# A change to a kernel

A Trainium2 kernel in raw Bass for eight cores. Each change is traced through the code before it is run; then its result is given, and at the end why.

## The inputs

From the reference program:

~~~python
kernel_name = 'mk_seq_preln_d1_jaxref_1024_941ef7'
def setup_inputs(seed: int = 0):
    np.random.seed(seed)
    _w = jnp.asarray
    def _L0_attn_setup():
        import jax, jax.numpy as jnp
        import numpy as np
        INF_APPROX = 1e+30
        ROTARY_BASE = 10000.0
        D_HEAD = 128
        def _rope(x, base=ROTARY_BASE):
            _, length, _, width = x.shape
            half = width // 2
            positions = jnp.arange(length, dtype=x.dtype)
            dims = jnp.arange(half, dtype=x.dtype)
            ang_freqs = jnp.power(base, -dims / half)
            radians = positions[:, None] * ang_freqs[None, :]
            cos = jnp.cos(radians)[None, :, None, :]
            sin = jnp.sin(radians)[None, :, None, :]
            even, odd = jnp.split(x, 2, axis=-1)
            return jnp.concatenate([even * cos - odd * sin, even * sin + odd * cos], axis=-1)
        key = jax.random.key(seed)
        k1, k2, k3, k4, k5 = jax.random.split(key, 5)
        B, T, M, H, D = (2, 4096, 1024, 8, 128)
        n_layer = 24
        x = jax.random.normal(k1, (B, T, M), dtype=jnp.float32)
        std_qkv = M ** (-0.5)
        std_o = (M * 2 * n_layer) ** (-0.5)
        w_aq = jnp.zeros((M, H, D), dtype=jnp.float32)
        w_ak = std_qkv * jax.random.normal(k3, (M, H, D), dtype=jnp.float32)
        w_av = std_qkv * jax.random.normal(k4, (M, H, D), dtype=jnp.float32)
        w_ao = std_o * jax.random.normal(k5, (H, D, M), dtype=jnp.float32)
        return {'x': x, 'w_aq': w_aq, 'w_ak': w_ak, 'w_av': w_av, 'w_ao': w_ao}
    _L0_attn_in = _L0_attn_setup()
    def _L0_ffn_setup():
        import jax, jax.numpy as jnp
        import numpy as np
        D, H, E, K, S = (1024, 2048, 8, 2, 1)
        B, L = (4, 2048)
        key = jax.random.key(seed)
        ks = jax.random.split(key, 9)
        std = 0.02
        return {'x': jax.random.normal(ks[0], (B, L, D), dtype=jnp.float32), 'router_w': jax.random.normal(ks[1], (E, D), dtype=jnp.float32) * std, 'experts_bias': jnp.zeros((E,), dtype=jnp.float32), 'w1': jax.random.normal(ks[2], (E, D, H), dtype=jnp.float32) * std, 'w3': jax.random.normal(ks[3], (E, D, H), dtype=jnp.float32) * std, 'w2': jax.random.normal(ks[4], (E, H, D), dtype=jnp.float32) * std, 'sw1': jax.random.normal(ks[5], (S, D, H), dtype=jnp.float32) * std, 'sw3': jax.random.normal(ks[6], (S, D, H), dtype=jnp.float32) * std, 'sw2': jax.random.normal(ks[7], (S, H, D), dtype=jnp.float32) * std}
    _L0_ffn_in = _L0_ffn_setup()
    _d = {
        "L0_attn_x": _L0_attn_in["x"],
        "L0_attn_w_aq": _L0_attn_in["w_aq"],
        "L0_attn_w_ak": _L0_attn_in["w_ak"],
        "L0_attn_w_av": _L0_attn_in["w_av"],
        "L0_attn_w_ao": _L0_attn_in["w_ao"],
        "L0_ffn_router_w": _L0_ffn_in["router_w"],
        "L0_ffn_experts_bias": _L0_ffn_in["experts_bias"],
        "L0_ffn_w1": _L0_ffn_in["w1"],
        "L0_ffn_w3": _L0_ffn_in["w3"],
        "L0_ffn_w2": _L0_ffn_in["w2"],
        "L0_ffn_sw1": _L0_ffn_in["sw1"],
        "L0_ffn_sw3": _L0_ffn_in["sw3"],
        "L0_ffn_sw2": _L0_ffn_in["sw2"],
    }
    _x0 = _d["L0_attn_x"]
    _d["L0_attn_x"] = jax.random.normal(jax.random.fold_in(jax.random.key(seed), 1), (8, 2048, 1024), dtype=_x0.dtype)
    del _x0
    return _d
~~~

## The kernel

This version passes the check below. Parts that the changes do not touch are left out, as marked.

~~~python
import numpy as np
import ml_dtypes
import concourse.bass as bass
import concourse.mybir as mybir
from concourse.bass_utils import run_bass_kernel_spmd
from contextlib import ExitStack
F32 = mybir.dt.float32
BF16 = mybir.dt.bfloat16
I32 = mybir.dt.int32
AF = mybir.ActivationFunctionType
ALU = mybir.AluOpType
AX = mybir.AxisListType
T = 2048
DM = 1024
NH = 8
DH = 128
NE = 8
HF = 2048
KC = DM // 128
NTT = T // 128
NB = 39
NSH = NTT
NBLK = NSH + NB
NEG = -1e30
EPS = 1e-5
VP = 130
XR = 10
SKIP = 8192
def host_consts():
# ... lines 30 to 37 left out
    ident = np.eye(128)
    tri = np.where(r[:, None] > r[None, :], NEG, 0.0)
    rot = np.zeros((128, 128))
    rot[r[:64], r[:64] + 64] = -1.0
    rot[r[:64] + 64, r[:64]] = 1.0
    before = np.where(r[:, None] < r[None, :], 1.0, 0.0)
    cb = np.concatenate([ident, tri, rot.T, before, np.ones((128, 128))], 1).astype(ml_dtypes.bfloat16)
    row = np.concatenate([8.0 - np.arange(8), 128.0 * np.arange(16), np.arange(NB)])
    cf = np.concatenate([np.tile(row, (128, 1)), np.arange(2)[None, :] * 128 + r[:, None],
                         np.arange(8)[None, :] * 128 + r[:, None], np.full((128, 1), -0.5),
                         np.full((128, 1), 0.5)], 1).astype(np.float32)
    ci = (np.arange(NTT)[None, :] * 128 + r[:, None]).astype(np.int32)
    tb0 = np.zeros((NB * 128, 2), dtype=np.int32)
    tb0[:, 0] = T + np.tile(r, NB)
    return {"c_csn": csn, "c_b": np.ascontiguousarray(cb), "c_f": np.ascontiguousarray(cf),
            "c_i": np.ascontiguousarray(ci), "c_tb": tb0,
            "c_zf": np.zeros((128, DM), dtype=np.float32),
            "c_zb": np.zeros((128, DM), dtype=ml_dtypes.bfloat16)}
NCF = 8 + 16 + NB + 2 + 8 + 2
def build_nc():
    nc = bass.Bass("TRN2", target_bir_lowering=False)
    def inp(name, shape, dt):
        return nc.dram_tensor(name, shape, dt, kind="ExternalInput").ap()
    x_d = inp("x", [T, DM], F32)
    wq_d = inp("wq", [128, 8192], F32)
    wk_d = inp("wk", [128, 8192], F32)
    wv_d = inp("wv", [128, 8192], F32)
    wo_d = inp("wo", [128, 8192], F32)
    rw_d = inp("rw", [128, 64], F32)
    eb_d = inp("eb", [NE], F32)
    w13_d = inp("w13", [(NE + 1) * 2 * 128, 16384], F32)
    w2_d = inp("w2", [(NE + 1) * 8 * 128, 2048], F32)
    csn_d = inp("c_csn", [128, 2 * T], F32)
    cb_d = inp("c_b", [128, 640], BF16)
    cf_d = inp("c_f", [128, NCF], F32)
    ci_d = inp("c_i", [128, NTT], I32)
    tb0_d = inp("c_tb", [NB * 128, 2], I32)
    zf_d = inp("c_zf", [128, DM], F32)
    zb_d = inp("c_zb", [128, DM], BF16)
    out_d = nc.dram_tensor("out", [T + 128, DM], F32, kind="ExternalOutput").ap()
    w13b_d = nc.dram_tensor("w13b", [(NE - 1) * 2 * 128, 16384], BF16).ap()
    xn2_d = nc.dram_tensor("xn2", [T + 128, DM], BF16).ap()
    tb_d = nc.dram_tensor("tb", [NB * 128, 2], I32).ap()
    def sb(name, n, dt=BF16):
        return nc.alloc_sbuf_tensor(name, [128, n], dt)
    w13 = sb("w13s", 32768)
    w2v = sb("w2v", NTT * NH * VP)
    ot = sb("ot", 8 * T)
    wvo = sb("wvo", 8192)
    al = sb("al", 21504)
    xr_t = sb("xr", 3 * DM, F32)
    xn_t = sb("xn", 2 * DM)
    cb = sb("cb", 640)
    cf = sb("cf", NCF, F32)
    rwT = sb("rwT", 64)
    bias_rep = sb("bias_rep", 8, F32)
    stat = sb("stat", 4 * 12, F32)
    mv = sb("mv", 4 * 2, F32)
    lnp = sb("lnp", 4 * 3, F32)
    mxs = sb("mxs", 8, F32)
    negm = sb("negm", 2, F32)
    rl = sb("rl", 8, F32)
    lg = sb("lg", 128, F32)
    ci = sb("ci", NTT, I32)
    wvo_f = wvo[:, :].bitcast(F32)
    wvo_i = wvo[:, :].bitcast(I32)
    r_c, r_oh1, r_oh2 = (wvo_f[:, i * 128:(i + 1) * 128] for i in range(3))
    r_m = wvo_f[:, 384:480]
    r_e = wvo_f[:, 480:512]
    r_b = wvo_f[:, 512:512 + NB * 3]
    r_sel = wvo[:, 1280:1408]
    slot_i = wvo_i[:, 704:736]
    pk = wvo_i[:, 736:800]
    idx13 = wvo_i[:, 800:800 + NB * 2]
    idx2 = wvo_i[:, 960:960 + NB * 8]
    tbl = wvo_i[:, 1280:1280 + NB * 2]
    identb, trimask, rotm = cb[:, 0:128], cb[:, 128:256], cb[:, 256:384]
    beforem, onesm = cb[:, 384:512], cb[:, 512:640]
    w8 = cf[:, 0:8]
    thr = cf[:, 8:24]
    iob = cf[:, 24:24 + NB]
    pcol13 = cf[:, 24 + NB:26 + NB]
    pcol2 = cf[:, 26 + NB:34 + NB]
    mhalf = cf[:, 34 + NB:35 + NB]
    phalf = cf[:, 35 + NB:36 + NB]
    wq_s = w13[:, 0:8192]
    wk_s = w13[:, 8192:16384]
    xnT = w13[:, 16384:32768]
    va = w2v[:, :].rearrange("p (t h c) -> p t h c", t=NTT, h=NH)
    w2_s = w2v[:, 0:16384]
    def qk_s(h, which):
        o = (h % 2) * 4096 + which * 2048
        return al[:, o:o + 2048]
# ... lines 131 to 133 left out
    qb = [al[:, 14336 + i * 512:14336 + (i + 1) * 512] for i in range(2)]
    sq = [al[:, 15360 + i * 512:15360 + (i + 1) * 512] for i in range(2)]
    obf = [al[:, 16384 + i * 512:16384 + (i + 1) * 512] for i in range(2)]
    alf = al[:, :].bitcast(F32)
    t1a = [alf[:, 8704 + i * 512:8704 + (i + 1) * 512] for i in range(2)]
    t1b = [alf[:, 9728 + i * 512:9728 + (i + 1) * 512] for i in range(2)]
    xn2T = [al[:, i * 1024:(i + 1) * 1024] for i in range(XR)]
    eo = [al[:, 10240 + i * 512:10240 + (i + 1) * 512] for i in range(4)]
    eoT = [al[:, 12288 + i * 2048:12288 + (i + 1) * 2048] for i in range(2)]
    slu = [al[:, 16384 + i * 512:16384 + (i + 1) * 512] for i in range(2)]
    yt = [alf[:, 8704 + i * 1024:8704 + (i + 1) * 1024] for i in range(2)]
    xr = [xr_t[:, i * DM:(i + 1) * DM] for i in range(3)]
    xn = [xn_t[:, i * DM:(i + 1) * DM] for i in range(2)]
    otf = ot[:, :].bitcast(F32)
    xl = [otf[:, i * DM:(i + 1) * DM] for i in range(8)]
    def xs_of(g):
        return xl[g % 8] if g < NTT else xr[g % 3]
    xrb = xr_t[:, :].bitcast(BF16)
    xgT = [xrb[:, i * 1024:(i + 1) * 1024] for i in range(2)]
    yt3 = yt + [xr[2]]
    def yt_of(n):
        return yt[n % 2] if n < NSH else yt3[(n - NSH) % 3]
    def yt_free(n):
        return n - 1 if n < NSH + 2 else n - 2
    ps = [nc.alloc_psum_tensor(f"ps{i}", [128, 512], F32).ap() for i in range(8)]
    psb = [p[:, :].bitcast(BF16) for p in ps]
    stack = ExitStack()
    nc._ch_stack = stack
    def sem(name):
        return stack.enter_context(nc.semaphore(name))
    ld_c = sem("ld_c")
    ld_ci = sem("ld_ci")
    ld_xl = [sem(f"ld_xl{i}") for i in range(8)]
    ld_w = [sem(f"ld_w{i}") for i in range(3)]
    ld_wo = sem("ld_wo")
    ld_tab = sem("ld_tab")
    ld_x = [sem(f"ld_x{i}") for i in range(3)]
    init_d = sem("init_d")
    st_x2 = [sem(f"st_x2{i}") for i in range(3)]
    st_xn = [sem(f"st_xn{i}") for i in range(2)]
    precast = sem("precast")
    ls13 = [sem(f"ls13_{i}") for i in range(4)]
    ls2 = [sem(f"ls2_{i}") for i in range(8)]
    l13 = [sem(f"l13_{i}") for i in range(2)]
    st_w = [sem(f"st_w{i}") for i in range(2)]
    cp_w = sem("cp_w")
    l2 = [sem(f"l2_{i}") for i in range(8)]
    ld_xg = [sem(f"ld_xg{i}") for i in range(2)]
    acc_y = sem("acc_y")
    sc_tb = sem("sc_tb")
    ld_tb = sem("ld_tb")
    vone = sem("vone")
    ln_st = sem("ln_st")
    ln_ag = sem("ln_ag")
    ln_pl = sem("ln_pl")
    xn_act = sem("xn_act")
    ln_tp = sem("ln_tp")
    ln_te = sem("ln_te")
    v_pe = sem("v_pe")
    v_evd = sem("v_evd")
    v_eva = sem("v_eva")
    pj_pe = sem("pj_pe")
    rp_qb = sem("rp_qb")
    rp_rot = sem("rp_rot")
    rp_cos = sem("rp_cos")
    rp_sin = sem("rp_sin")
    rp_out = sem("rp_out")
    sq_pl = sem("sq_pl")
    nm_pe = sem("nm_pe")
    mx_dve = sem("mx_dve")
    ng_pl = sem("ng_pl")
    sc_pe = sem("sc_pe")
    ex_act = sem("ex_act")
    pv_pe = sem("pv_pe")
    rl_dve = sem("rl_dve")
    o_ev = sem("o_ev")
    ot_pe = sem("ot_pe")
    ot_ev = sem("ot_ev")
    wo_pe = sem("wo_pe")
    x2_dve = sem("x2_dve")
    lg_pe = sem("lg_pe")
    lg_ev = sem("lg_ev")
    rt = sem("rt")
    rt_act = sem("rt_act")
    rt_pe = sem("rt_pe")
    a_pe = sem("a_pe")
    si_act = sem("si_act")
    eo_dve = sem("eo_dve")
    tp_pe = sem("tp_pe")
    te_dve = sem("te_dve")
    w2f_pe = sem("w2f_pe")
    y_act = sem("y_act")
    y_dve = sem("y_dve")
    xt_pe = sem("xt_pe")
    xt_act = sem("xt_act")
    RT_SEL = 15
    RT_SLOT = 37
    RT_IDX = 54
    def steps(h):
        s = 0
        for qc in range(4):
            for kt in range(4 * qc + 4):
                yield s, qc, kt
                s += 1
    QSTART = (0, 4, 12, 24)
    def sp_prog(e):
        e.dma_start(out=cb[:, :], in_=cb_d).then_inc(ld_c, 16)
        e.dma_start(out=cf[:, :], in_=cf_d).then_inc(ld_c, 16)
        for tt in range(NTT):
            if tt >= 8:
                e.wait_ge(xn_act, tt - 7)
            e.dma_start(out=xl[tt % 8], in_=x_d[tt * 128:(tt + 1) * 128, :]).then_inc(ld_xl[tt % 8], 16)
        e.dma_start(out=ci[:, :], in_=ci_d).then_inc(ld_ci, 16)
        e.dma_start(out=bias_rep[:, :],
                    in_=eb_d.rearrange("(a b) -> a b", a=1).broadcast_to([128, 8])).then_inc(ld_ci, 16)
        for g in range(NTT, NTT + 3):
            e.dma_start(out=xr[g % 3], in_=x_d[(g - 16) * 128:(g - 15) * 128, :]).then_inc(ld_x[g % 3], 16)
        e.dma_start(out=tb_d, in_=tb0_d).then_inc(init_d, 16)
        e.dma_start(out=xn2_d[T:T + 128, :], in_=zb_d).then_inc(init_d, 16)
        e.dma_start(out=out_d[T:T + 128, :], in_=zf_d).then_inc(init_d, 16)
        for tt in range(NTT):
            g = NTT + tt
            e.wait_ge(x2_dve, 2 * tt + 2)
            e.dma_start(out=out_d[tt * 128:(tt + 1) * 128, :], in_=xr[g % 3]).then_inc(st_x2[g % 3], 16)
            e.wait_ge(xn_act, g + 1)
            e.dma_start(out=xn2_d[tt * 128:(tt + 1) * 128, :], in_=xn[tt % 2]).then_inc(st_xn[tt % 2], 16)
            if tt + 3 < NTT:
                e.wait_ge(st_x2[g % 3], 16 * (tt // 3 + 1))
                e.dma_start(out=xr[g % 3], in_=x_d[(tt + 3) * 128:(tt + 4) * 128, :]).then_inc(ld_x[g % 3], 16)
        e.wait_ge(sc_tb, 16 * 32)
        e.dma_start(out=tbl[:, :].rearrange("p (b c) -> p b c", c=2),
                    in_=tb_d.rearrange("(b p) c -> p b c", p=128)).then_inc(ld_tb, 16)
        for i in range(3):
            e.wait_ge(st_x2[i], 16 * len(range((i - 16) % 3, 16, 3)))
        e.wait_ge(init_d, 48)
        e.wait_ge(acc_y, 16 * NBLK)
    def pool_ln(e, g):
        p = lnp[:, (g % 4) * 3:(g % 4) * 3 + 3]
        m = mv[:, (g % 4) * 2:(g % 4) * 2 + 2]
        e.wait_ge(ln_ag, g + 1)
        if g >= 4:
            e.wait_ge(xn_act, g - 3)
        e.tensor_scalar_add(p[:, 0:1], m[:, 1:2], EPS).then_inc(ln_pl, 1)
        e.wait_ge(ln_pl, 3 * g + 1)
        e.tensor_tensor(p[:, 1:2], p[:, 0:1], mhalf, ALU.pow).then_inc(ln_pl, 1)
        e.wait_ge(ln_pl, 3 * g + 2)
        e.tensor_scalar(p[:, 2:3], m[:, 0:1], p[:, 1:2], -1.0, ALU.mult, ALU.mult).then_inc(ln_pl, 1)
    def pool_rope(e, r):
        h, which, ts = r // 8, (r % 8) // 4, r % 4
        dst = qk_s(h, which)[:, ts * 512:(ts + 1) * 512]
        e.wait_ge(rp_cos, r + 1)
        e.wait_ge(rp_sin, r + 1)
        e.tensor_add(dst, t1a[r % 2], t1b[r % 2]).then_inc(rp_out, 1)
        e.wait_ge(rp_out, r + 1)
        if r >= 2:
            e.wait_ge(nm_pe, r - 1)
        e.tensor_mul(sq[r % 2], dst, dst).then_inc(sq_pl, 1)
    def pool_bound(e, h):
        nm = negm[:, h % 2:h % 2 + 1]
        e.wait_ge(mx_dve, 2 * h + 2)
        if h >= 2:
            e.wait_ge(ex_act, 40 * (h - 1))
        e.tensor_mul(mxs[:, 2:3], mxs[:, 0:1], mxs[:, 1:2]).then_inc(ng_pl, 1)
        e.wait_ge(ng_pl, 4 * h + 1)
        e.tensor_scalar_add(mxs[:, 3:4], mxs[:, 2:3], 1e-30).then_inc(ng_pl, 1)
        e.wait_ge(ng_pl, 4 * h + 2)
        e.tensor_tensor(mxs[:, 4:5], mxs[:, 3:4], phalf, ALU.pow).then_inc(ng_pl, 1)
        e.wait_ge(ng_pl, 4 * h + 3)
        e.tensor_scalar_mul(nm, mxs[:, 4:5], -1.02 / DH).then_inc(ng_pl, 1)
    def pool_precast(e, i):
        e.dma_start(out=w13b_d[(i - 4) * 64:(i - 3) * 64, :], in_=w13_d[i * 64:(i + 1) * 64, :],
                    max_dma_last_dim=8192).then_inc(precast, 16)
    def pool_acc(e, lim, n):
        e.wait_ge(y_act, n + 1)
        e.wait_ge(y_dve, n + 1)
        if n > 0:
            e.wait_ge(acc_y, 16 * n)
        if n < NSH:
            g = NTT + n
            e.wait_ge(st_x2[g % 3], 16 * (n // 3 + 1))
            e.dma_start(out=out_d[n * 128:(n + 1) * 128, :], in_=yt_of(n),
                        accum_op=ALU.add).then_inc(acc_y, 16)
        else:
            b = n - NSH
            if b == 0:
                e.wait_ge(init_d, 48)
            e.indirect_dma_start(out=out_d, out_offset=bass.IndirectOffsetOnAxis(ap=tbl[:, 2 * b:2 * b + 1], axis=0),
                                 in_=yt_of(n), in_offset=None, bounds_check=lim, oob_is_err=True,
                                 compute_op=ALU.add).then_inc(acc_y, 16)
    def pool_g13(e, lim, b, k):
        e.wait_ge(a_pe, 4 * (NSH + b - 1) + 2 * k + 2)
        e.indirect_dma_start(out=w13[:, k * 16384:(k + 1) * 16384], out_offset=None, in_=w13b_d,
                             in_offset=bass.IndirectOffsetOnAxis(ap=idx13[:, 2 * b + k:2 * b + k + 1], axis=0),
                             bounds_check=lim, oob_is_err=False).then_inc(l13[k], 16)
    def pool_stage(e, c):
        e.wait_ge(wo_pe, 32)
        e.dma_start(out=ot[:, c * 8192:(c + 1) * 8192], in_=w13_d[0:128, c * 8192:(c + 1) * 8192],
                    max_dma_last_dim=8192).then_inc(st_w[c], 16)
    def pool_w2first(e, j):
        e.wait_ge(w2f_pe, 8 * (NSH - 1) + j + 1)
        e.dma_start(out=w2_s[:, j * 2048:(j + 1) * 2048],
                    in_=w2_d[j * 128:(j + 1) * 128, :]).then_inc(l2[j], 16)
    def pool_g2(e, lim, b, j):
        e.wait_ge(w2f_pe, 8 * (NSH + b - 1) + j + 1)
        e.indirect_dma_start(out=w2_s[:, j * 2048:(j + 1) * 2048], out_offset=None, in_=w2_d[0:NE * 1024, :],
                             in_offset=bass.IndirectOffsetOnAxis(ap=idx2[:, 8 * b + j:8 * b + j + 1], axis=0),
                             bounds_check=lim, oob_is_err=False).then_inc(l2[j], 16)
    def pool_xg(e, lim, b):
        if b >= 2:
            e.wait_ge(xt_pe, b - 1)
        e.indirect_dma_start(out=xn[b % 2], out_offset=None, in_=xn2_d,
                             in_offset=bass.IndirectOffsetOnAxis(ap=tbl[:, 2 * b:2 * b + 1], axis=0),
                             bounds_check=lim, oob_is_err=True).then_inc(ld_xg[b % 2], 16)
    def pool_prog(e):
        limt = e.to_reg(T + 127)
        lims = e.to_reg(NB * 128 - 1)
        lim13 = e.to_reg((NE - 1) * 256 - 1)
        lim2 = e.to_reg(NE * 1024 - 1)
        e.dma_start(out=wvo[:, :], in_=wv_d, max_dma_last_dim=8192).then_inc(ld_w[0], 16)
        e.dma_start(out=wq_s, in_=wq_d, max_dma_last_dim=8192).then_inc(ld_w[1], 16)
        e.dma_start(out=wk_s, in_=wk_d, max_dma_last_dim=8192).then_inc(ld_w[2], 16)
        e.dma_start(out=al[:, 8192:12288], in_=csn_d, max_dma_last_dim=8192).then_inc(ld_tab, 16)
        e.dma_start(out=rwT[:, :], in_=rw_d).then_inc(ld_tab, 16)
        e.memset(va[:, :, :, 128:129], 1.0).then_inc(vone, 1)
        e.wait_ge(ld_c, 32)
        npc = 4
        for g in range(NTT):
            pool_ln(e, g)
            if g in (7, 11, 15):
                pool_precast(e, npc)
                npc += 1
        for r in range(64):
# ... lines 366 to 371 left out
            if r == 7:
                e.wait_ge(v_pe, 32)
                e.dma_start(out=wvo[:, :], in_=wo_d, max_dma_last_dim=8192).then_inc(ld_wo, 16)
        e.wait_ge(pj_pe, 64)
        for c in range(4):
            i = NE * 2 + c // 2
            e.dma_start(out=w13[:, c * 8192:(c + 1) * 8192],
                        in_=w13_d[i * 128:(i + 1) * 128, (c % 2) * 8192:(c % 2 + 1) * 8192],
                        max_dma_last_dim=8192).then_inc(ls13[c], 16)
        e.wait_ge(pv_pe, 320)
        for j in range(8):
            i = NE * 8 + j
            e.dma_start(out=w2_s[:, j * 2048:(j + 1) * 2048],
                        in_=w2_d[i * 128:(i + 1) * 128, :]).then_inc(ls2[j], 16)
        pool_ln(e, 16)
        pool_ln(e, 17)
        for n in range(NSH):
            if 2 * n + 2 < NTT:
                pool_ln(e, 16 + 2 * n + 2)
            if n >= 1:
                pool_acc(e, limt, n - 1)
            if 2 * n + 3 < NTT:
                pool_ln(e, 16 + 2 * n + 3)
            if npc < NE * 4:
                pool_precast(e, npc)
                npc += 1
            if n == 10:
                e.wait_ge(init_d, 48)
                e.wait_ge(rt, RT_SLOT)
            if 10 <= n < 14:
                for i in range(8 * (n - 10), 8 * (n - 9)):
                    e.indirect_dma_start(
                        out=tb_d, out_offset=bass.IndirectOffsetOnAxis(ap=slot_i[:, i:i + 1], axis=0),
                        in_=pk[:, 2 * i:2 * i + 2], in_offset=None,
                        bounds_check=lims, oob_is_err=True).then_inc(sc_tb, 16)
            if n == 14:
                e.wait_ge(ld_tb, 16)
                e.wait_ge(st_xn[0], 128)
                e.wait_ge(st_xn[1], 128)
                e.wait_ge(ln_tp, 32)
                pool_xg(e, limt, 0)
                pool_xg(e, limt, 1)
            if n in (9, 11):
                pool_stage(e, (n - 9) // 2)
            if n == NSH - 1:
                for c in (2, 3):
                    e.wait_ge(a_pe, 4 * n + c + 1)
                    e.dma_start(out=w13[:, c * 8192:(c + 1) * 8192],
                                in_=w13_d[128:256, (c % 2) * 8192:(c % 2 + 1) * 8192],
                                max_dma_last_dim=8192).then_inc(l13[1], 16)
        for n in range(NSH, NBLK):
            b = n - NSH
            e.wait_ge(a_pe, 4 * n + 1)
            if b > 1:
                pool_g2(e, lim2, b - 1, 6)
                pool_g2(e, lim2, b - 1, 7)
            if b == 0:
                for j in range(8):
                    pool_w2first(e, j)
                e.wait_ge(rt, RT_IDX)
                e.wait_ge(precast, 16 * 28)
            if b + 1 < NB:
                pool_g13(e, lim13, b + 1, 0)
            if b > 0:
                for j in range(3):
                    pool_g2(e, lim2, b, j)
            pool_acc(e, limt, n - 1)
            e.wait_ge(a_pe, 4 * n + 3)
            if b + 2 < NB:
                pool_xg(e, limt, b + 2)
            if b > 0:
                for j in range(3, 6):
                    pool_g2(e, lim2, b, j)
            if b + 1 < NB:
                pool_g13(e, lim13, b + 1, 1)
        pool_g2(e, lim2, NB - 1, 6)
        pool_g2(e, lim2, NB - 1, 7)
        pool_acc(e, limt, NBLK - 1)
    def pe_proj(e, r, k0, k1):
        h, which, ts = r // 8, (r % 8) // 4, r % 4
        w = wq_s if which == 0 else wk_s
        if k0 == 0:
            if r >= 2:
                e.wait_ge(rp_cos, r - 1)
                e.wait_ge(rp_qb, r - 1)
            else:
                e.wait_ge(v_evd, 16)
                e.wait_ge(v_eva, 16)
                e.wait_ge(ln_te, 16)
            e.wait_ge(ld_w[1 + which], 16)
        for kc in range(k0, k1):
            mm = e.matmul(ps[r % 2], w[:, kc * 1024 + h * 128:kc * 1024 + (h + 1) * 128],
                          xnT[:, kc * T + ts * 512:kc * T + ts * 512 + 512], start=kc == 0, stop=kc == KC - 1)
            if kc == KC - 1:
                mm.then_inc(pj_pe, 1)
    def pe_rot(e, r, n_ot):
        e.wait_ge(rp_qb, r + 1)
        if r > 0:
            e.wait_ge(rp_sin, r)
        if n_ot > 0:
            e.wait_ge(ot_ev, n_ot)
        e.matmul(ps[2], rotm, qb[r % 2], start=True, stop=True).then_inc(rp_rot, 1)
    def pe_nrm(e, r):
        e.wait_ge(sq_pl, r + 1)
        if r % 4 == 0 and r > 0:
            e.wait_ge(mx_dve, r // 4)
        e.matmul(ps[3], onesm, sq[r % 2], start=r % 4 == 0, stop=r % 4 == 3).then_inc(nm_pe, 1)
# ... lines 479 to 505 left out
    def pe_ot(e, i, n_rot):
        e.wait_ge(o_ev, 2 * i + 2)
        e.wait_ge(rp_sin, n_rot)
        if i > 0:
            e.wait_ge(ot_ev, i)
        for q in range(4):
            mm = e.transpose(psb[2][:, q * 128:(q + 1) * 128], obf[i % 2][:, q * 128:(q + 1) * 128], identb)
        mm.then_inc(ot_pe, 1)
    def pe_wo(e, tt, n_c):
        if tt > 0:
            e.wait_ge(x2_dve, 2 * tt)
        if n_c > 0:
            e.wait_ge(y_act, n_c)
            e.wait_ge(y_dve, n_c)
        for hf in range(2):
            for h in range(NH):
                mm = e.matmul(ps[6 + hf], ot[:, h * T + tt * 128:h * T + (tt + 1) * 128],
                              wvo[:, h * 1024 + hf * 512:h * 1024 + (hf + 1) * 512], start=h == 0, stop=h == NH - 1)
            mm.then_inc(wo_pe, 1)
    def pe_lnt(e, g, bank):
        e.wait_ge(xn_act, g + 1)
        for kc in range(KC):
            mm = e.transpose(psb[bank][:, kc * 128:(kc + 1) * 128], xn[g % 2][:, kc * 128:(kc + 1) * 128], identb)
        mm.then_inc(ln_tp, 1)
    def pe_lt(e, tt):
        if tt > 0:
            e.wait_ge(ln_te, 16 + tt)
            e.wait_ge(lg_ev, tt)
        pe_lnt(e, 16 + tt, 3)
    def pe_lg(e, tt):
        e.wait_ge(ln_te, 16 + tt + 1)
        for kc in range(KC):
            mm = e.matmul(ps[3][:, 0:8], xn2T[tt % XR][:, kc * 128:(kc + 1) * 128], rwT[:, kc * 8:(kc + 1) * 8],
                          start=kc == 0, stop=kc == KC - 1)
        mm.then_inc(lg_pe, 1)
    def pe_a(e, n, c):
        cc = 4 * n + c
        if cc >= 2:
            e.wait_ge(si_act, cc - 1)
            e.wait_ge(eo_dve, cc - 1)
        if n < NSH:
            e.wait_ge(ls13[c], 16)
            e.wait_ge(ln_te, 16 + n + 1)
            xs = xn2T[n % XR]
        else:
            b = n - NSH
            if c >= 2:
                e.wait_ge(l13[1], 16 * (b + 2))
            elif b > 0:
                e.wait_ge(l13[0], 16 * b)
            else:
                e.wait_ge(cp_w, 4 * c + 4)
            e.wait_ge(xt_act, b + 1)
            xs = xgT[b % 2]
        for kc in range(KC):
            w = c * 8192 + kc * 1024
            e.matmul(ps[cc % 2], xs[:, kc * 128:(kc + 1) * 128], w13[:, w:w + 512], start=kc == 0, stop=kc == KC - 1)
            mm = e.matmul(ps[4 + cc % 2], xs[:, kc * 128:(kc + 1) * 128], w13[:, w + 512:w + 1024],
                          start=kc == 0, stop=kc == KC - 1)
        mm.then_inc(a_pe, 1)
    def pe_t(e, n, c):
        cc = 4 * n + c
        e.wait_ge(eo_dve, cc + 1)
        if cc > 0:
            e.wait_ge(te_dve, cc)
        for q in range(4):
            mm = e.transpose(psb[2][:, q * 128:(q + 1) * 128], eo[cc % 4][:, q * 128:(q + 1) * 128], identb)
        mm.then_inc(tp_pe, 1)
    def pe_c(e, n, n_wo):
        e.wait_ge(te_dve, 4 * n + 4)
        e.wait_ge(x2_dve, 2 * n_wo)
        if n > 0:
            e.wait_ge(y_act, n)
            e.wait_ge(y_dve, n)
        for hc in range(16):
            if hc % 2 == 0:
                if n < NSH:
                    e.wait_ge(ls2[hc // 2], 16)
                else:
                    e.wait_ge(l2[hc // 2], 16 * (n - NSH + 1))
            for hf in range(2):
                w = hc * 1024 + hf * 512
                mm = e.matmul(ps[6 + hf], eoT[n % 2][:, hc * 128:(hc + 1) * 128], w2_s[:, w:w + 512],
                              start=hc == 0, stop=hc == 15)
            if hc % 2 == 1:
                mm.then_inc(w2f_pe, 1)
    def pe_xt(e, b):
        e.wait_ge(ld_xg[b % 2], 16 * (b // 2 + 1))
        if b > 0:
            e.wait_ge(xt_act, b)
        for kc in range(KC):
            mm = e.transpose(psb[3][:, kc * 128:(kc + 1) * 128], xn[b % 2][:, kc * 128:(kc + 1) * 128], identb)
        mm.then_inc(xt_pe, 1)
    def pe_rank(e):
        sel3 = r_sel[:, :].rearrange("p (t x) -> p t x", x=8)
        e.wait_ge(rt, RT_SEL)
        e.matmul(ps[3][:, 0:128], beforem, r_sel[:, :], start=True, stop=False, skip_group_check=True)
        for tt in range(NTT - 1):
            m = NTT - 1 - tt
            e.matmul(ps[3][:, (tt + 1) * 8:128], onesm, sel3[:, tt:tt + 1, :].broadcast_to([128, m, 8]),
                     start=False, stop=False, skip_group_check=True)
        for tt in range(NTT):
            mm = e.matmul(ps[3][:, 128:136], onesm, r_sel[:, tt * 8:(tt + 1) * 8], start=False,
                          stop=tt == NTT - 1, skip_group_check=True)
        mm.then_inc(rt_pe, 1)
    def pe_prog(e):
        e.wait_ge(ld_c, 32)
        for tt in range(NTT + 1):
            if tt < NTT:
                if tt >= 2:
                    e.wait_ge(ln_te, tt - 1)
                pe_lnt(e, tt, 2 + tt % 2)
            if tt > 0:
                v = tt - 1
                e.wait_ge(ln_te, v + 1)
                e.wait_ge(ld_w[0], 16)
                if v >= 2:
                    e.wait_ge(v_evd, v - 1)
                    e.wait_ge(v_eva, v - 1)
                for hf in range(2):
                    for kc in range(KC):
# ... lines 627 to 673 left out
        for n in range(NBLK):
# ... lines 675 to 687 left out
            pe_t(e, n, 0)
            if NSH - 1 <= n < NBLK - 1:
                pe_xt(e, n + 1 - NSH)
            if n == 9:
                pe_rank(e)
# ... lines 693 to 705 left out
    def dve_stats(e, g):
        st = stat[:, (g % 4) * 12:(g % 4) * 12 + 12]
        if g < NTT:
            e.wait_ge(ld_xl[g % 8], 16 * (g // 8 + 1))
        else:
            e.wait_ge(x2_dve, 2 * (g - NTT) + 2)
        if g >= 4:
            e.wait_ge(ln_pl, 3 * (g - 3))
        e.bn_stats(st[:, 0:6], xs_of(g)[:, 0:512]).then_inc(ln_st, 1)
        e.bn_stats(st[:, 6:12], xs_of(g)[:, 512:1024]).then_inc(ln_st, 1)
        e.wait_ge(ln_st, 2 * g + 2)
        e.bn_aggr(mv[:, (g % 4) * 2:(g % 4) * 2 + 2], st).then_inc(ln_ag, 1)
    def dve_cos(e, r):
        e.wait_ge(rp_qb, r + 1)
        if r == 0:
            e.wait_ge(ld_tab, 32)
        if r >= 2:
            e.wait_ge(rp_out, r - 1)
        ts = r % 4
        e.tensor_mul(t1a[r % 2], ps[r % 2], cs_s[:, ts * 512:(ts + 1) * 512]).then_inc(rp_cos, 1)
    def dve_sin(e, r):
        ts = r % 4
        e.wait_ge(rp_rot, r + 1)
        if r >= 2:
            e.wait_ge(rp_out, r - 1)
        e.tensor_mul(t1b[r % 2], ps[2], sn_s[:, ts * 512:(ts + 1) * 512]).then_inc(rp_sin, 1)
    def dve_mx(e, r):
        q = r // 4
        e.wait_ge(nm_pe, r + 1)
        if q >= 2:
            e.wait_ge(ng_pl, 4 * (q // 2))
        e.reduce_max(mxs[:, q % 2:q % 2 + 1], ps[3], axis=AX.X).then_inc(mx_dve, 1)
    def dve_oev(e, i):
        h, qc = i // 4, i % 4
        e.wait_ge(pv_pe, 40 * h + QSTART[qc] + 4 * qc + 4)
        if i >= 2:
            e.wait_ge(ot_pe, i - 1)
        for k in range(2):
            o3 = ps[6 + k].rearrange("p (a c) -> p a c", a=2)
            r2 = rl[:, (i % 2) * 4 + 2 * k:(i % 2) * 4 + 2 * k + 2].rearrange("p (a c) -> p a c", c=1)
            e.reciprocal(r2, o3[:, :, 128:129]).then_inc(rl_dve, 1)
            e.wait_ge(rl_dve, 2 * i + k + 1)
            e.tensor_mul(obf[i % 2][:, k * 256:(k + 1) * 256].rearrange("p (a c) -> p a c", a=2), o3[:, :, 0:128],
                         r2.broadcast_to([128, 2, 128])).then_inc(o_ev, 1)
    def dve_otev(e, i):
        h, qc = i // 4, i % 4
        e.wait_ge(ot_pe, i + 1)
        e.tensor_copy(ot[:, h * T + qc * 512:h * T + (qc + 1) * 512], psb[2][:, 0:512]).then_inc(ot_ev, 1)
    def dve_x2(e, tt):
        g = NTT + tt
        e.wait_ge(ld_x[g % 3], 16 * (tt // 3 + 1))
        for hf in range(2):
            e.wait_ge(wo_pe, 2 * tt + hf + 1)
            xs = xr[g % 3][:, hf * 512:(hf + 1) * 512]
            e.tensor_add(xs, xs, ps[6 + hf]).then_inc(x2_dve, 1)
        dve_stats(e, g)
    def dve_lg(e, tt):
        e.wait_ge(lg_pe, tt + 1)
        e.tensor_add(lg[:, tt * 8:(tt + 1) * 8], ps[3][:, 0:8], bias_rep[:, :]).then_inc(lg_ev, 1)
    def dve_mul(e, n, c):
        cc = 4 * n + c
        e.wait_ge(a_pe, cc + 1)
        e.wait_ge(si_act, cc + 1)
        if cc >= 4:
            e.wait_ge(tp_pe, cc - 3)
        e.tensor_mul(eo[cc % 4], ps[4 + cc % 2], slu[cc % 2]).then_inc(eo_dve, 1)
    def dve_tev(e, n, c):
        cc = 4 * n + c
        e.wait_ge(tp_pe, cc + 1)
        if n >= 2:
            e.wait_ge(w2f_pe, 8 * (n - 1))
        e.tensor_copy(eoT[n % 2][:, c * 512:(c + 1) * 512], psb[2][:, 0:512]).then_inc(te_dve, 1)
    def dve_y(e, n):
        e.wait_ge(w2f_pe, 8 * n + 8)
        if n >= 2:
            e.wait_ge(acc_y, 16 * yt_free(n))
        if n < NSH:
            e.tensor_copy(yt_of(n)[:, 512:1024], ps[7]).then_inc(y_dve, 1)
        else:
            b = n - NSH
            e.wait_ge(ld_tb, 16)
            e.tensor_scalar_mul(yt_of(n)[:, 512:1024], ps[7],
                                tbl[:, 2 * b + 1:2 * b + 2].bitcast(F32)).then_inc(y_dve, 1)
    def r3(t, a=0):
        return t[:, a:a + 128].rearrange("p (t x) -> p t x", x=8)
    def rm(i):
        return r_m[:, i * 16:(i + 1) * 16]
    def bc8(t):
        return t.rearrange("p (t o) -> p t o", o=1).broadcast_to([128, 16, 8])
    def bce(t):
        return t.rearrange("p (o x) -> p o x", o=1).broadcast_to([128, 16, 8])
    def dve_route_top(e, rnd, k):
        src = lg if rnd == 0 else r_oh2
        if rnd == 0:
            e.wait_ge(lg_ev, 16)
        else:
            e.wait_ge(rt, k)
        e.tensor_reduce(rm(rnd), r3(src), AX.X, ALU.max).then_inc(rt, 1)
        e.wait_ge(rt, k + 1)
        e.tensor_tensor(r3(r_c), r3(src), bc8(rm(rnd)), ALU.is_equal).then_inc(rt, 1)
        e.wait_ge(rt, k + 2)
        e.tensor_tensor(r3(r_c), r3(r_c), bce(w8), ALU.mult).then_inc(rt, 1)
    def dve_route_hot(e, rnd, k):
        oh = r_oh1 if rnd == 0 else r_oh2
        e.wait_ge(rt, k + 3)
        e.tensor_reduce(rm(2), r3(r_c), AX.X, ALU.max).then_inc(rt, 1)
        e.wait_ge(rt, k + 4)
        e.tensor_scalar_max(rm(2), rm(2), 1.0).then_inc(rt, 1)
        e.wait_ge(rt, k + 5)
        e.tensor_tensor(r3(oh), r3(r_c), bc8(rm(2)), ALU.is_equal).then_inc(rt, 1)
        e.wait_ge(rt, k + 6)
        if rnd == 0:
            e.scalar_tensor_tensor(r_oh2[:, :], r_oh1[:, :], NEG, lg[:, :], ALU.mult, ALU.add).then_inc(rt, 1)
        else:
            e.tensor_sub(rm(3), rm(0), rm(1)).then_inc(rt, 1)
            e.tensor_add(r_sel[:, :], r_oh1[:, :], r_oh2[:, :]).then_inc(rt, 1)
    n8, nb, ca, cb8 = (r_e[:, i * 8:(i + 1) * 8] for i in range(4))
    ea, eb2, sk = (r_b[:, i * NB:(i + 1) * NB] for i in range(3))
    def dve_route_pack(e):
        k = RT_SEL
        e.wait_ge(rt_pe, 1)
        e.wait_ge(rt_act, 2)
        pk4 = pk[:, :].rearrange("p (t k c) -> p t k c", t=16, k=2)
        pkf = pk[:, :].bitcast(F32).rearrange("p (t k c) -> p t k c", t=16, k=2)
        e.tensor_copy(n8, ps[3][:, 128:136]).then_inc(rt, 1)
        e.tensor_copy(pk4[:, :, 0, 0], ci[:, :]).then_inc(rt, 1)
        e.tensor_copy(pk4[:, :, 1, 0], ci[:, :]).then_inc(rt, 1)
        e.tensor_copy(pkf[:, :, 0, 1], rm(4)).then_inc(rt, 1)
        e.tensor_copy(pkf[:, :, 1, 1], rm(5)).then_inc(rt, 1)
        e.wait_ge(rt, k + 5)
        e.tensor_tensor(r_c[:, :].rearrange("p (x j) -> p x j", j=16),
                        n8.rearrange("p (x o) -> p x o", o=1).broadcast_to([128, 8, 16]),
                        thr.rearrange("p (o j) -> p o j", o=1).broadcast_to([128, 8, 16]), ALU.is_gt).then_inc(rt, 1)
        e.wait_ge(rt, k + 6)
        e.tensor_reduce(nb, r_c[:, :].rearrange("p (x j) -> p x j", j=16), AX.X, ALU.add).then_inc(rt, 1)
        e.wait_ge(rt, k + 7)
        e.tensor_scalar_max(nb[:, 0:1], nb[:, 0:1], 1.0).then_inc(rt, 1)
    def dve_route_cum(e):
        k = RT_SEL + 8
        for sh, src, dst in ((1, nb, ca), (2, ca, cb8), (4, cb8, ca)):
            e.wait_ge(rt, k)
            e.tensor_copy(dst[:, 0:sh], src[:, 0:sh]).then_inc(rt, 1)
            e.tensor_add(dst[:, sh:8], src[:, sh:8], src[:, 0:8 - sh]).then_inc(rt, 1)
            k += 2
    def dve_route_slot(e):
        k = RT_SEL + 14
        sl2 = slot_i[:, :].rearrange("p (t k) -> p t k", k=2)
        e.wait_ge(rt, k)
        e.tensor_sub(cb8, ca, nb).then_inc(rt, 1)
        e.wait_ge(rt, k + 1)
        e.scalar_tensor_tensor(r3(r_c), bce(cb8), 128.0, ps[3][:, 0:128].rearrange("p (t x) -> p t x", x=8),
                               ALU.mult, ALU.add).then_inc(rt, 1)
        e.wait_ge(rt, k + 2)
        e.tensor_mul(r_oh1[:, :], r_oh1[:, :], r_c[:, :]).then_inc(rt, 1)
        e.tensor_mul(r_oh2[:, :], r_oh2[:, :], r_c[:, :]).then_inc(rt, 1)
        e.wait_ge(rt, k + 4)
        e.tensor_reduce(rm(0), r3(r_oh1), AX.X, ALU.add).then_inc(rt, 1)
        e.tensor_reduce(rm(1), r3(r_oh2), AX.X, ALU.add).then_inc(rt, 1)
        e.wait_ge(rt, k + 6)
        e.tensor_copy(sl2[:, :, 0], rm(0)).then_inc(rt, 1)
        e.tensor_copy(sl2[:, :, 1], rm(1)).then_inc(rt, 1)
    def dve_route_blk(e):
        k = RT_SLOT
        e.tensor_scalar(ea, iob, ca[:, 0:1], None, ALU.is_ge).then_inc(rt, 1)
        k += 1
        for x in range(1, 8):
            src, dst = (ea, eb2) if x % 2 else (eb2, ea)
            e.wait_ge(rt, k)
            e.scalar_tensor_tensor(dst, iob, ca[:, x:x + 1], src, ALU.is_ge, ALU.add).then_inc(rt, 1)
            k += 1
        e.wait_ge(rt, k)
        e.tensor_scalar_min(ea, eb2, 7.0).then_inc(rt, 1)
    def dve_route_idx(e):
        k = RT_SLOT + 9
        e.wait_ge(rt, k)
        e.memset(sk[:, 0:1], 0.0).then_inc(rt, 1)
        e.tensor_tensor(sk[:, 1:NB], ea[:, 1:NB], ea[:, 0:NB - 1], ALU.is_equal).then_inc(rt, 1)
        k += 2
# ... lines 884 to 894 left out
    def dve_unstage(e, c, q0):
        e.wait_ge(a_pe, 4 * (NSH - 1) + c + 1)
        e.wait_ge(st_w[c], 16)
        for q in range(q0, q0 + 2):
            o = c * 8192 + q * 2048
            e.tensor_copy(w13[:, o:o + 2048], ot[:, o:o + 2048]).then_inc(cp_w, 1)
    def dve_prog(e):
        for tt in range(3):
# ... lines 903 to 918 left out
        for h in range(NH):
            for s, qc, kt in steps(h):
                if kt == 4 * qc + 3:
                    dve_oev(e, 4 * h + qc)
                if h + 1 < NH:
# ... lines 924 to 928 left out
                    if s in (21, 33):
                        dve_mx(e, r0 + (3 if s == 21 else 7))
                if (s == 2 and h > 0) or s in (7, 16, 28):
                    dve_otev(e, n_ot)
# ... lines 933 to 939 left out
        for n in range(NBLK):
# ... lines 941 to 949 left out
            if n == 10:
                dve_route_slot(e)
            if n == NSH - 1:
                dve_unstage(e, 0, 0)
            dve_mul(e, n, 1)
            if n > 0:
                dve_y(e, n - 1)
            dve_tev(e, n, 0)
            if n == NSH - 1:
                dve_unstage(e, 0, 2)
            if n == 8:
# ... lines 961 to 964 left out
            dve_tev(e, n, 1)
            if n == NSH - 1:
                dve_unstage(e, 1, 0)
            if 2 * n + 3 < NTT:
# ... lines 969 to 978 left out
            dve_tev(e, n, 2)
            if n == NSH - 1:
                dve_unstage(e, 1, 2)
            if n == 8:
# ... lines 983 to 987 left out
    def act_apply(e, g):
        p = lnp[:, (g % 4) * 3:(g % 4) * 3 + 3]
        e.wait_ge(ln_pl, 3 * g + 3)
        if g >= 2:
            e.wait_ge(ln_tp, g - 1)
        if g >= NTT + 2:
            e.wait_ge(st_xn[g % 2], 16 * ((g - NTT) // 2))
        e.activation(xn[g % 2], xs_of(g), AF.Identity, bias=p[:, 2:3], scale=p[:, 1:2]).then_inc(xn_act, 1)
    def act_lte(e, tt):
        e.wait_ge(ln_tp, 16 + tt + 1)
        if tt >= XR:
            e.wait_ge(a_pe, 4 * (tt - XR) + 4)
        e.activation(xn2T[tt % XR], psb[3], AF.Copy).then_inc(ln_te, 1)
    def act_qb(e, r):
        e.wait_ge(pj_pe, r + 1)
        if r >= 2:
            e.wait_ge(rp_rot, r - 1)
        e.activation(qb[r % 2], ps[r % 2], AF.Copy).then_inc(rp_qb, 1)
    def act_exp(e, h, s, qc, kt):
        k = 40 * h + s
        c0 = 128 * max(kt - 4 * qc, 0)
        if s == 0:
            e.wait_ge(ng_pl, 4 * h + 4)
        e.wait_ge(sc_pe, k + 1)
        if k >= 4:
            e.wait_ge(pv_pe, k - 3)
        e.activation(pt[k % 4][:, c0:512], ps[4 + k % 2][:, c0:512], AF.Exp, bias=negm[:, h % 2:h % 2 + 1],
                     scale=1.0 / DH).then_inc(ex_act, 1)
    def act_silu(e, n, c):
        cc = 4 * n + c
        e.wait_ge(a_pe, cc + 1)
        if cc >= 2:
            e.wait_ge(eo_dve, cc - 1)
        e.activation(slu[cc % 2], ps[cc % 2], AF.Silu).then_inc(si_act, 1)
    def act_y(e, n):
        e.wait_ge(w2f_pe, 8 * n + 8)
        if n >= 2:
            e.wait_ge(acc_y, 16 * yt_free(n))
        if n < NSH:
            e.activation(yt_of(n)[:, 0:512], ps[6], AF.Copy).then_inc(y_act, 1)
        else:
            b = n - NSH
            e.wait_ge(ld_tb, 16)
            e.activation(yt_of(n)[:, 0:512], ps[6], AF.Copy,
                         scale=tbl[:, 2 * b + 1:2 * b + 2].bitcast(F32)).then_inc(y_act, 1)
    def act_prog(e):
# ... lines 1034 to 1057 left out
        for n in range(NBLK):
# ... lines 1059 to 1064 left out
            if n > 0:
                act_y(e, n - 1)
            if NSH - 1 <= n < NBLK - 1:
                b = n + 1 - NSH
                e.wait_ge(xt_pe, b + 1)
                e.activation(xgT[b % 2], psb[3], AF.Copy).then_inc(xt_act, 1)
# ... lines 1071 to 1090 left out
def kernel(L0_attn_x, L0_attn_w_aq, L0_attn_w_ak, L0_attn_w_av, L0_attn_w_ao,
# ... lines 1092 to 1096 left out
    def f32(a):
        return np.asarray(a, dtype=np.float32)
    def rows(w, n):
        return np.ascontiguousarray(f32(w).reshape(n, 128, -1).transpose(1, 0, 2).reshape(128, -1))
# ... lines 1101 to 1106 left out
    eb = np.ascontiguousarray(f32(L0_ffn_experts_bias))
    w1 = np.concatenate([f32(L0_ffn_w1), f32(L0_ffn_sw1)], axis=0).reshape(NE + 1, 8, 128, 4, 512)
    w3 = np.concatenate([f32(L0_ffn_w3), f32(L0_ffn_sw3)], axis=0).reshape(NE + 1, 8, 128, 4, 512)
    w13 = np.stack([w1, w3], axis=4).transpose(0, 3, 2, 1, 4, 5).reshape(NE + 1, 2, 2, 128, 8192)
    w13 = np.ascontiguousarray(w13.transpose(0, 1, 3, 2, 4)).reshape(-1, 16384)
    w2 = np.concatenate([f32(L0_ffn_w2), f32(L0_ffn_sw2)], axis=0).reshape(NE + 1, 8, 2, 128, 1024)
    w2 = np.ascontiguousarray(w2.transpose(0, 1, 3, 2, 4)).reshape(-1, 2048)
    if _nc_cache is None:
        _nc_cache = build_nc()
    nc = _nc_cache
    shared = {"wq": wq, "wk": wk, "wv": wv, "wo": wo, "rw": rw, "eb": eb, "w13": w13, "w2": w2, **_consts}
    in_maps = [dict(shared, x=np.ascontiguousarray(x[bi])) for bi in range(8)]
    res = run_bass_kernel_spmd(nc, in_maps, core_ids=list(range(8)))
    return np.stack([np.asarray(r["out"], dtype=np.float32)[:T] for r in res.results], axis=0)
~~~

## The check

Each version is built for the chip and then run in the instruction-level simulator with its race detector on. The run must end, and the outputs must be finite and agree with the reference within bounds. A version can fail by a data race, a semaphore race, a deadlock, NaN or inf, wrong values, a read of memory that it has not written, or a refusal by the build. The simulator fills memory that was never written with NaN and refuses most reads of bytes that still belong to an earlier tile.

## Change 1, to the kernel above

~~~diff
--- before.py
+++ after.py
@@ -76,6 +76,8 @@
     zb_d = inp("c_zb", [128, DM], BF16)
     out_d = nc.dram_tensor("out", [T + 128, DM], F32, kind="ExternalOutput").ap()
     w13b_d = nc.dram_tensor("w13b", [(NE - 1) * 2 * 128, 16384], BF16).ap()
+    w13z_d = nc.dram_tensor("w13z", [128, 16384], BF16).ap()
+    w2z_d = nc.dram_tensor("w2z", [512, 2048], BF16).ap()
     xn2_d = nc.dram_tensor("xn2", [T + 128, DM], BF16).ap()
     tb_d = nc.dram_tensor("tb", [NB * 128, 2], I32).ap()
     def sb(name, n, dt=BF16):
@@ -172,6 +174,10 @@
     st_x2 = [sem(f"st_x2{i}") for i in range(3)]
     st_xn = [sem(f"st_xn{i}") for i in range(2)]
     precast = sem("precast")
+    cast_z13 = sem("cast_z13")
+    cast_z2 = sem("cast_z2")
+    lz13 = sem("lz13")
+    lz2 = sem("lz2")
     ls13 = [sem(f"ls13_{i}") for i in range(4)]
     ls2 = [sem(f"ls2_{i}") for i in range(8)]
     l13 = [sem(f"l13_{i}") for i in range(2)]
@@ -263,6 +269,16 @@
         e.wait_ge(sc_tb, 16 * 32)
         e.dma_start(out=tbl[:, :].rearrange("p (b c) -> p b c", c=2),
                     in_=tb_d.rearrange("(b p) c -> p b c", p=128)).then_inc(ld_tb, 16)
+        e.wait_ge(cast_z13, 32)
+        for c in (2, 3):
+            e.wait_ge(a_pe, 4 * (NSH - 1) + c + 1)
+            e.dma_start(out=w13[:, c * 8192:(c + 1) * 8192],
+                        in_=w13z_d[:, (c % 2) * 8192:(c % 2 + 1) * 8192]).then_inc(lz13, 16)
+        e.wait_ge(cast_z2, 16)
+        for j in range(4, 8):
+            e.wait_ge(w2f_pe, 8 * (NSH - 1) + j + 1)
+            e.dma_start(out=w2_s[:, j * 2048:(j + 1) * 2048],
+                        in_=w2z_d[(j - 4) * 128:(j - 3) * 128, :]).then_inc(lz2, 16)
         for i in range(3):
             e.wait_ge(st_x2[i], 16 * len(range((i - 16) % 3, 16, 3)))
         e.wait_ge(init_d, 48)
@@ -303,6 +319,11 @@
     def pool_precast(e, i):
         e.dma_start(out=w13b_d[(i - 4) * 64:(i - 3) * 64, :], in_=w13_d[i * 64:(i + 1) * 64, :],
                     max_dma_last_dim=8192).then_inc(precast, 16)
+    def pool_cast_z13(e, i):
+        e.dma_start(out=w13z_d[i * 64:(i + 1) * 64, :], in_=w13_d[128 + i * 64:128 + (i + 1) * 64, :],
+                    max_dma_last_dim=8192).then_inc(cast_z13, 16)
+    def pool_cast_z2(e):
+        e.dma_start(out=w2z_d[:, :], in_=w2_d[512:1024, :]).then_inc(cast_z2, 16)
     def pool_acc(e, lim, n):
         e.wait_ge(y_act, n + 1)
         e.wait_ge(y_dve, n + 1)
@@ -321,6 +342,8 @@
                                  in_=yt_of(n), in_offset=None, bounds_check=lim, oob_is_err=True,
                                  compute_op=ALU.add).then_inc(acc_y, 16)
     def pool_g13(e, lim, b, k):
+        if b < NE:
+            e.wait_ge(precast, 16 * 4 * b)
         e.wait_ge(a_pe, 4 * (NSH + b - 1) + 2 * k + 2)
         e.indirect_dma_start(out=w13[:, k * 16384:(k + 1) * 16384], out_offset=None, in_=w13b_d,
                              in_offset=bass.IndirectOffsetOnAxis(ap=idx13[:, 2 * b + k:2 * b + k + 1], axis=0),
@@ -411,14 +434,12 @@
                 e.wait_ge(ln_tp, 32)
                 pool_xg(e, limt, 0)
                 pool_xg(e, limt, 1)
+            if n in (3, 5):
+                pool_cast_z13(e, (n - 3) // 2)
+            if n == 7:
+                pool_cast_z2(e)
             if n in (9, 11):
                 pool_stage(e, (n - 9) // 2)
-            if n == NSH - 1:
-                for c in (2, 3):
-                    e.wait_ge(a_pe, 4 * n + c + 1)
-                    e.dma_start(out=w13[:, c * 8192:(c + 1) * 8192],
-                                in_=w13_d[128:256, (c % 2) * 8192:(c % 2 + 1) * 8192],
-                                max_dma_last_dim=8192).then_inc(l13[1], 16)
         for n in range(NSH, NBLK):
             b = n - NSH
             e.wait_ge(a_pe, 4 * n + 1)
@@ -426,10 +447,9 @@
                 pool_g2(e, lim2, b - 1, 6)
                 pool_g2(e, lim2, b - 1, 7)
             if b == 0:
-                for j in range(8):
+                for j in range(4):
                     pool_w2first(e, j)
                 e.wait_ge(rt, RT_IDX)
-                e.wait_ge(precast, 16 * 28)
             if b + 1 < NB:
                 pool_g13(e, lim13, b + 1, 0)
             if b > 0:
@@ -550,7 +570,10 @@
         else:
             b = n - NSH
             if c >= 2:
-                e.wait_ge(l13[1], 16 * (b + 2))
+                if b > 0:
+                    e.wait_ge(l13[1], 16 * b)
+                else:
+                    e.wait_ge(lz13, 32)
             elif b > 0:
                 e.wait_ge(l13[0], 16 * b)
             else:
@@ -581,8 +604,12 @@
             if hc % 2 == 0:
                 if n < NSH:
                     e.wait_ge(ls2[hc // 2], 16)
+                elif hc < 8:
+                    e.wait_ge(l2[hc // 2], 16 * (n - NSH + 1))
+                elif n > NSH:
+                    e.wait_ge(l2[hc // 2], 16 * (n - NSH))
                 else:
-                    e.wait_ge(l2[hc // 2], 16 * (n - NSH + 1))
+                    e.wait_ge(lz2, 16 * (hc // 2 - 3))
             for hf in range(2):
                 w = hc * 1024 + hf * 512
                 mm = e.matmul(ps[6 + hf], eoT[n % 2][:, hc * 128:(hc + 1) * 128], w2_s[:, w:w + 512],
@@ -839,7 +866,7 @@
         e.wait_ge(rt, k + 6)
         e.tensor_reduce(nb, r_c[:, :].rearrange("p (x j) -> p x j", j=16), AX.X, ALU.add).then_inc(rt, 1)
         e.wait_ge(rt, k + 7)
-        e.tensor_scalar_max(nb[:, 0:1], nb[:, 0:1], 1.0).then_inc(rt, 1)
+        e.tensor_scalar_max(nb, nb, 1.0).then_inc(rt, 1)
     def dve_route_cum(e):
         k = RT_SEL + 8
         for sh, src, dst in ((1, nb, ca), (2, ca, cb8), (4, cb8, ca)):
~~~

### Trace

**Step 1. Inventory, in the diff's order.**
- Two DRAM tensors: `w13z` [128, 16384] and `w2z` [512, 2048], both BF16.
- Four semaphores: `cast_z13`, `cast_z2`, `lz13`, `lz2`.
- `sp_prog`: two loads into `w13` columns 16384 to 32767 (`lz13`), four into `w2_s` columns 8192 to 16383 (`lz2`).
- New `pool_cast_z13` and `pool_cast_z2`: DRAM-to-DRAM casts.
- `pool_g13`: gains `e.wait_ge(precast, 16 * 4 * b)` for `b < NE`.
- `pool_prog`: casts at n = 3, 5, 7; the direct w13 loads at n = 15 removed; `pool_w2first` only for j 0..3; the wait `precast, 16 * 28` removed.
- `pe_a` and `pe_c`: new thresholds on `l13[1]`, `l2`, `lz13`, `lz2`.
- `dve_route_pack`: the clamp covers all eight columns of `nb`.

**Step 2. New DRAM buffers: who writes them, and when?** `pool_cast_z13` runs with i = 0 and 1, writing rows 0..63 and 64..127 from `w13_d` rows 128..255, the second half of expert 0. Those are the rows that the removed loads read. SP waits `cast_z13, 32`, the sum of both DMAs, so no partial mixture can meet it. `pool_cast_z2` takes `w2_d[512:1024]`, j = 4..7 of expert 0, as one DMA, and SP waits for its full 16. Casting needs GpSimd issue, and it has it; the SP loads are BF16 to BF16. The first reads of both tensors are covered.

**Step 3. Are the new SP writes into `w13` and `w2_s` ordered against PE?** For c = 2, SP waits a_pe ≥ 4·15+2+1 = 63; for c = 3, 64. Those are the last shared-expert matmuls on those columns. For j = 4, w2f_pe ≥ 125; for j = 7, 128. These too follow the last shared-expert reads. The overwritten regions are free.

The next writers: `pool_g13(1, 1)` waits a_pe ≥ 4·16+2+2 = 68, after PE has passed `lz13, 32` for block 0. `pool_g2(1, 4)` waits w2f_pe ≥ 8·16+5 = 133, which PE increments only after consuming j = 4 of block 0. Ordered as well.

**Step 4. Do the shifted counts on `l13[1]` and `l2` agree?** Block 0, c ≥ 2 uses `lz13, 32`. Block 1 uses `l13[1] ≥ 16`, and exactly one DMA, `pool_g13(1, 1)`, has incremented it. Block 38 needs 16·38, with b = 1..38 issued. For `l2[0..3]`, block 0 needs 16 (`pool_w2first`) and block 38 needs 16·39. For `l2[4..7]`, block 1 needs 16 and block 38 needs 16·38. Each next DMA waits for PE's consumption of the previous one, so these have one DMA in flight. The counts fit.

**Step 5. Can SP hang?** SP reaches `cast_z13` after issuing the `tbl` load, which needs `sc_tb` 512 from Pool at n = 10..13. Pool at n = 14 needs `ld_tb`, already issued before SP's new waits. The casts come at n = 3, 5, 7. The a_pe and w2f_pe values come from n = 15, which asks for no new load. PE block 0 needs `lz13`, which SP issues after a_pe 63 and 64. No cycle shows in the printed lines; pe_prog, dve_prog and pool_prog are partly left out.

**Step 6. Does the clamp support the smaller precast need?** `tensor_scalar_max(nb, nb, 1.0)` keeps one `rt` increment, so `RT_SEL`, `RT_SLOT` and `RT_IDX` hold. Every expert now has at least one block, so ca[x] ≥ x+1, and block b's expert (the count of ca[x] ≤ b) is at most b. Expert e ≥ 1 occupies `w13b` rows (e-1)·256 upward, made of four precasts of 64 rows. Block b therefore needs the first 4·b precasts. Empty experts take a block each, yet eight experts over 4096 picks still fit 39 blocks. In arithmetic the threshold is right.

**Step 7. Is `precast ≥ 64` met only by the first four DMAs?** `pool_precast` issues with `.then_inc(precast, 16)` and no wait on `precast` between issues. i runs from 4 to 31, 28 DMAs, on the evidence of the removed wait for 16·28 (the rope loop's issues are left out). Pool's loop issues up to one per n until `npc` reaches 32, all before n = 16. So when `pool_g13(1, 0)` runs at b = 0, all 28 have been issued and any number may be in flight.

The value 64 is a sum of +1 increments from 16 SDMA engines across 28 DMAs. The Trainium skill's DMA page says that DMAs are not ordered even on one queue, and that two DMAs in flight sharing a semaphore let a wait pass before the earlier one has landed. Fast engines of precast 5 or 6 can supply increments that a slow engine of precast 4 has not yet posted. Nothing else on Pool, PE or SP waits on `precast`. The removed line had required the whole sum, which no mixture could fake. With the intermediate thresholds 64, 128, …, 384, different increments can meet the wait; only b = 7 with 448 is the full sum.

The consequence: the gather can read `w13b` rows 0..127, whose writes are not proven complete. That makes it a possible data race too, but through the same wait.

**Step 8. The same question for `lz2`.** SP issues j = 4..7, each waiting only on w2f_pe 125..128, never on the earlier load's completion. All four can be in flight, sharing `lz2`. PE then waits 16·(hc//2 − 3): 16 at hc = 8, 32 at hc = 10, 48 at hc = 12, 64 at hc = 14. At 16, engines finishing j = 5 early can fill in for a straggler of j = 4, and PE would read `w2_s` columns 8192 to 10239 before they land. Only 64 is safe. The removed `pool_w2first` loads for j 4..7 had a semaphore each, `l2[j]`. This is a second instance of the fault. `lz13` escapes because both of its PE waits ask for 32.

**Step 9. Remaining places.** The casts at n = 3, 5, 7 share Pool's queue with precasts but write distinct DRAM rows. The SBUF layout is unchanged. The DVE clamp runs in place over 8 columns behind `rt, k + 7`. None of these adds a fault.

**Step 10. Weighing.** Addressing, counts and consumption order hold. Two new families of waits take a partial sum of a semaphore that several unordered DMAs raise: `precast` at 64 to 384 and `lz2` at 16 to 48. The earliest is `precast` before `pool_g13(1, 0)`; it is structural, independent of timing. The stale read behind it depends on timing, so wrong values rank lower. A pass would require the detector to treat DMAs of one queue as completing in order, which the skill denies. The forecast is that the run is stopped by a semaphore race.

Verdict before the run: it fails with a semaphore race (chance of passing: 22 in 100).

### Result

The version failed with a semaphore race.

~~~text
SemaphoreRace: PE (I-9379) waits for semaphore $128 lz2 >= 16, which can be met by SP (I-179) (incremented it to 16) and also by SP (I-185) (incremented it to 64): on hardware the wait may pass after either.
~~~

## Trying a fix

Step 8 found it: I-179 is SP's load for j = 4, I-185 the one for j = 7, and PE's `lz2` >= 16 belongs to hc = 8. Each load needs its own semaphore. Step 7's partial `precast` waits get one per expert, keeping the staged gathers.

~~~diff
--- before.py
+++ after.py
@@ -174,9 +174,9 @@
     st_x2 = [sem(f"st_x2{i}") for i in range(3)]
     st_xn = [sem(f"st_xn{i}") for i in range(2)]
-    precast = sem("precast")
+    precast = [sem(f"precast{i}") for i in range(NE - 1)]
     cast_z13 = sem("cast_z13")
     cast_z2 = sem("cast_z2")
     lz13 = sem("lz13")
-    lz2 = sem("lz2")
+    lz2 = [sem(f"lz2_{i}") for i in range(4)]
     ls13 = [sem(f"ls13_{i}") for i in range(4)]
     ls2 = [sem(f"ls2_{i}") for i in range(8)]
@@ -279,5 +279,5 @@
             e.wait_ge(w2f_pe, 8 * (NSH - 1) + j + 1)
             e.dma_start(out=w2_s[:, j * 2048:(j + 1) * 2048],
-                        in_=w2z_d[(j - 4) * 128:(j - 3) * 128, :]).then_inc(lz2, 16)
+                        in_=w2z_d[(j - 4) * 128:(j - 3) * 128, :]).then_inc(lz2[j - 4], 16)
         for i in range(3):
             e.wait_ge(st_x2[i], 16 * len(range((i - 16) % 3, 16, 3)))
@@ -319,5 +319,5 @@
     def pool_precast(e, i):
         e.dma_start(out=w13b_d[(i - 4) * 64:(i - 3) * 64, :], in_=w13_d[i * 64:(i + 1) * 64, :],
-                    max_dma_last_dim=8192).then_inc(precast, 16)
+                    max_dma_last_dim=8192).then_inc(precast[(i - 4) // 4], 16)
     def pool_cast_z13(e, i):
         e.dma_start(out=w13z_d[i * 64:(i + 1) * 64, :], in_=w13_d[128 + i * 64:128 + (i + 1) * 64, :],
@@ -344,5 +344,5 @@
     def pool_g13(e, lim, b, k):
         if b < NE:
-            e.wait_ge(precast, 16 * 4 * b)
+            e.wait_ge(precast[b - 1], 64)
         e.wait_ge(a_pe, 4 * (NSH + b - 1) + 2 * k + 2)
         e.indirect_dma_start(out=w13[:, k * 16384:(k + 1) * 16384], out_offset=None, in_=w13b_d,
@@ -610,5 +610,5 @@
                     e.wait_ge(l2[hc // 2], 16 * (n - NSH))
                 else:
-                    e.wait_ge(lz2, 16 * (hc // 2 - 3))
+                    e.wait_ge(lz2[hc // 2 - 4], 16)
             for hf in range(2):
                 w = hc * 1024 + hf * 512
~~~

Each `lz2[j - 4]` gains 16 once and is awaited at 16; each `precast[b - 1]` gains 64 from four casts and is awaited at 64, so no wait takes a partial sum. Nine more semaphores should fit. The remaining risk is that an early gather from `w13b` is judged against casts of later rows still in flight. The 32 unordered scatters into `tb_d` already pass, which suggests that actual rows are compared. A pass is likely. Chance of passing: 80 in 100.

The patched version passed the check.

The run confirms that the version passes, not each hunk alone, and it was not run on a chip. The `lz2` list cures the fault and gives up no overlap among SP's loads. "Step 7's partial `precast` waits get one per expert" presents a second fault; the printed `acc_y` waits already order the casts those waits need, so that split mends nothing and still waits only for casts up to the highest expert that a gather can need. No other printed place needs mending.

## Why change 1 failed

The deciding rule is in the Trainium skill's DMA page: the engines of a DMA finish independently and each posts its own +1, so with two DMAs in flight on one semaphore only their full sum shows that the earlier one has landed. Before the change `pool_w2first` raised a separate `l2[j]` for each of these loads. On a chip, the same wait could let PE read weights in `w2_s` before they land, so a chip can be harmed too (not run).

The trace in hindsight. The forecast was right. Step 8 decided it.

Step 7 is false in "any number may be in flight". Before `pool_g13(1, 0)`, `pool_acc(14)` waits `acc_y` ≥ 224, so accumulates 0 to 13 have finished. At least 17 precasts (three in the layernorm loop, the rest in the rope loop and at n = 0 to 12) precede the last of these on Pool's queue. By the strongly ordered semaphore write that the skill describes, with all 16 engines posting, they have landed: 272, above 64 and 128. Thresholds from 192 follow `acc_y` ≥ 256, after every precast. So Step 7's claims that precast 5 or 6 can fill in for precast 4, that different increments can meet the intermediate thresholds, and that the gather's rows are not proven complete, are false as well, and Step 8's `lz2` is not "a second instance" but the only one.

Step 10's "Two new families" and "The earliest is `precast`" fall too. The patched version splits `precast` as well, so its pass does not test this; the order of the printed waits does. Step 7 rested partly on left-out rope lines for the number of casts.

To carry over. When loads that had a semaphore each are moved onto a shared one, check whether several can be in flight while a wait takes less than their full sum. Before calling such a partial wait racy, look for a later DMA on the same queue whose full count was already awaited, and check that every engine the earlier DMAs used posted its own increment for it after its data.
